# A change to a kernel

A Trainium2 kernel in raw Bass. Each change is traced through the code before it is run; then its result is given, and at the end why.

## The inputs

From the reference program:

~~~python
kernel_name = 'mk_early_fusion_d1_tok_img256_r4_ac461f'
~~~

The reference program's inputs, by name, type and shape:

~~~text
x: float32 [4, 64, 128, 64]
txt: float32 [4, 512, 64]
L0_tok_W: float32 [64, 1152]
L0_attn_ln_gamma: float32 [64]
L0_attn_ln_beta: float32 [64]
L0_attn_Wq: float32 [64, 64]
L0_attn_bq: float32 [64]
L0_attn_Wk: float32 [64, 64]
L0_attn_bk: float32 [64]
L0_attn_Wv: float32 [64, 64]
L0_attn_bv: float32 [64]
L0_attn_Wpos: float32 [64, 64]
L0_attn_u_bias: float32 [4, 16]
L0_attn_v_bias: float32 [4, 16]
L0_attn_Wout: float32 [64, 64]
L0_attn_bout: float32 [64]
L0_ffn_Wq_pk: float32 [64, 512]
L0_ffn_pk_keys: float32 [2, 64, 8, 32]
L0_ffn_Wq: float32 [64, 512]
L0_ffn_keys_table: float32 [32768, 64]
L0_ffn_values_table: float32 [32768, 64]
L0_ffn_Wo: float32 [512, 64]
~~~

## The kernel

This version passes the check below. Parts that the changes do not touch are left out, as marked.

~~~python
from contextlib import ExitStack
import numpy as np
import concourse.bass as bass
from concourse import mybir
F32 = mybir.dt.float32
U32 = mybir.dt.uint32
I32 = mybir.dt.int32
ALU = mybir.AluOpType
ACT = mybir.ActivationFunctionType
AX = mybir.AxisListType
P = 128
B, C, T, V = 4, 64, 128, 64
PATCH, STRIDE = 16, 8
NPATCH = (T + STRIDE - PATCH) // STRIDE + 1
FREQ = PATCH // 2 + 1
D = 64
TXT = 512
S = V * NPATCH + TXT
NT = S // P
NTOK = V * NPATCH // P
H1, DH1 = 4, 16
H2, DH2 = 8, 64
NKEY, TOPK, DKEY = 64, 16, 32
NKV = NKEY * NKEY
EPS = 1e-5
LOWEST = -3.0e38
BANK = 512
SPANS = [(r0, TOPK // (r0 + 1)) for r0 in range(TOPK)]
NCAND = sum(n for _, n in SPANS)
RING = 4
def shape_constants():
# ... lines 32 to 38 left out
    rot = np.stack([np.concatenate([f, g], 0) / root for a in (lo, up)
                    for f, g in ((np.cos(a), np.cos(a)), (-np.sin(a), np.sin(a)))], 1).astype(np.float32)
    rot = np.ascontiguousarray(rot.reshape(D, 4, NT, P).transpose(2, 0, 1, 3))
# ... lines 42 to 45 left out
    own = np.zeros((P, 3, H1), np.float32)
# ... lines 47 to 56 left out
SELECT_PARTS = 8
def steps(after=True):
    def select(t, *parts):
        return [("select", t, n) for n in parts]
    order = []
# ... lines 62 to 81 stand in the diff
    e = [("pk", t, h) for h in range(H2)]
    s = select(NT + 1, *range(SELECT_PARTS))
    tail = ([e[0], ("store", t - 1), ("mix", t, 3), ("kT", t, 1)] + select(NT, 7) +
            [e[1], ("mix", t, 4), e[2], ("mix", t, 5), ("kT", t, 2), e[3], ("mix", t, 6), e[4], ("mix", t, 7), s[0],
             e[5], ("kT", t, 3), s[1], e[6], s[2], ("mix", NT, 0), e[7], s[3], s[4], ("final", t), s[5],
             ("store", t), ("mix", NT, 1), s[6], s[7]])
    return order + [s for s in tail if after or s[1] < NT]
def opening():
    order = [("q", 0), ("rot", 0)] + [("rel", 0, h) for h in range(H1)]
    order += [("project", 0), ("ln", 0), ("norm", 0), ("q", 1), ("sim", 0)]
    s = [("select", 0, n) for n in range(SELECT_PARTS)]
    order += s[0:1] + [("rot", 1)] + s[1:4]
    for h in range(H1):
# ... lines 95 to 100 left out
def numbered(order):
    uses = {"scores": {}, "unit": {}, "turned": {}, "misc": {}, "output": {}}
    total = dict.fromkeys(uses, 0)
    def take(what, key, n=1):
        uses[what][key] = total[what]
        total[what] += n
    for step in order:
        kind, t = step[:2]
        if kind in ("rel", "pk"):
            for what in ("scores", "unit", "output"):
                take(what, step)
            take("turned", step, -(-tiles_of(step) // 4))
        elif kind in ("rot", "sim"):
            take("scores", step)
        elif kind in ("q", "kT"):
            take("misc", step)
        elif kind == "project":
            take("misc", ("ctxT", t))
            take("output", step)
        elif kind == "norm":
            for name in ("xT", "qT", "pkT"):
                take("misc", (name, t))
        elif kind == "final":
            take("misc", ("oT", t))
            take("output", step)
    return uses, total
def next_scores(order, n):
    for i in range(n + 1, len(order)):
        kind, t = order[i][:2]
        if kind in ("rel", "pk", "rot", "sim"):
            source = {"rot": ("q", t), "sim": ("norm", t), "pk": ("kT", t, order[i][-1] // 2)}.get(kind)
            return order[i] if source not in order[n + 1:i] else None
    return None
def program(nc, a, out):
    OPENING, BATCH, LAST = opening(), steps(), steps(after=False)
    opening_no, opening_total = numbered(OPENING)
    batch_no, batch_total = numbered(BATCH)
    last_no, _ = numbered(LAST)
# ... lines 139 to 148 left out
    with ExitStack() as ctx:
        def sb(name, shape, dt=F32):
            return ctx.enter_context(nc.sbuf_tensor(name, shape, dt))
        def sem(name):
            return ctx.enter_context(nc.semaphore(name))
        ps = ctx.enter_context(nc.psum_tensor("ps", [P, 8 * BANK], F32))
        S_ps = ps[:, 0:4 * BANK]
        X_ps = ps[:, 3 * BANK:4 * BANK]
        T_ps = [ps[:, (4 + i) * BANK:(5 + i) * BANK] for i in range(2)]
        O_ps = ps[:, 6 * BANK:7 * BANK]
        M_ps = ps[:, 7 * BANK:8 * BANK]
        REL_OUT, PK_OUT = O_ps[:, 192:256], O_ps[:, 256:320]
        kfeat = sb("kfeat", [P, S])
        xt = [sb(f"xt{i}", [D, P + 1]) for i in range(2)]
        h0 = [sb(f"h0{i}", [P, D]) for i in range(2)]
        v1 = sb("v1", [P, NT, D])
        kT = sb("kT", [P, H2 // 2, S])
        v2 = sb("v2", [P, NT, H2, DH2])
        union = sb("union", [P, 16384])
        xin = [union[:, i * T * V:(i + 1) * T * V] for i in range(2)]
# ... lines 169 to 172 left out
        rot_prod = sb("rot_prod", [D, 4 * H1 * P])
        sim = sb("sim", [P, 2 * H2, NKEY])
# ... lines 175 to 178 left out
        qfeat = union[:, 14336:15872]
        wq2 = sb("wq2", [D, P]); wk2 = sb("wk2", [D, P]); wv = sb("wv", [D, D]); wout = sb("wout", [D, D])
        wpos = sb("wpos", [D, 2, H1, D])
# ... lines 182 to 187 left out
        own = sb("own", [P, 3 * H1]); iota = sb("iota", [P, NCAND]); offs = sb("offs", [P, H2 * TOPK])
# ... lines 189 to 191 left out
        h0s = kT[:, 0, 768:1536].rearrange("p (t d) -> p t d", t=NT)
        vst = kT[:, 1, 768:1536].rearrange("p (t d) -> p t d", t=NT)
        kst = kT[D:P, 2, :]
        txts = v2[:, 8:, :, :].rearrange("p a b c -> p (a b c)")[:, 0:B * 4 * D].rearrange("p (b t d) -> p b t d", b=B, t=4)
        ln_n = kT[:, 0, 0:768].rearrange("p (t d) -> p t d", t=NT)
        ln_q = kT[:, 1, 0:768].rearrange("p (t d) -> p t d", t=NT)
        xTs = kT[0:D, 2, :]
        embT = kT[0:D, 3, 0:NTOK * P]
        stat = sb("stat", [P, 6, NT])
        tl_n = sb("tl_n", [P, 1, D]); tl_q = sb("tl_q", [P, 1, D])
        qq = sb("qq", [P, P + 1])
        rowmax = sb("rowmax", [P, 2]); rowsum = sb("rowsum", [P, 2]); rowinv = sb("rowinv", [P, 2])
        ctx1 = sb("ctx1", [P, D]); ctxT = sb("ctxT", [D, P]); x2T = sb("x2T", [D, P])
        h1 = [sb(f"h1{i}", [P, D]) for i in range(4)]
        q2T = [sb(f"q2T{i}", [P, 4, P]) for i in range(4)]
        pkT = union[:, 15872:16384].rearrange("p (a b) -> p a b", a=4)
        best = sb("best", [P, 16, TOPK]); best_i = sb("best_i", [P, 16, TOPK], U32)
        i1s = sb("i1s", [P, H2, TOPK])
        cand = sb("cand", [P, H2, NCAND])
        fin = sb("fin", [P, H2, TOPK]); fin_pos = sb("fin_pos", [P, H2, TOPK], U32)
# ... lines 212 to 215 left out
        k2 = sb("k2", [P, H2 // 2, 2 * DH2])
        ao = sb("ao", [P, H2 * DH2]); aoT = sb("aoT", [P, 4, P])
        outt = [sb(f"outt{i}", [P, D]) for i in range(2)]
        weights_in = sem("weights_in"); consts_set = sem("consts_set")
        wtok_made = sem("wtok_made"); wtok_out = sem("wtok_out"); wtok_in = sem("wtok_in"); w18_used = sem("w18_used")
        bias_made = sem("bias_made")
# ... lines 222 to 228 stand in the diff
        turned = sem("turned")
        turned_kept = sem("turned_kept")
        pv_ready = sem("pv_ready")
# ... lines 232 to 237 stand in the diff
        exp_asked = sem("exp_asked"); exp_made = sem("exp_made")
        index_ready = sem("index_ready")
        gathered = [sem(f"gathered{i}") for i in range(RING)]
        rows_free = sem("rows_free")
        k2_ready = sem("k2_ready"); pk_out = sem("pk_out")
        out_done = [sem(f"out_done{i}") for i in range(2)]
        xT_dram = nc.dram_tensor("xT_scratch", (D, B * S + 1), F32, kind="Internal").ap()
        h0_dram = nc.dram_tensor("h0_scratch", (B * S, D), F32, kind="Internal").ap()
        k_dram = nc.dram_tensor("k_scratch", (D, B * S), F32, kind="Internal").ap()
        v_dram = nc.dram_tensor("v_scratch", (B * S, D), F32, kind="Internal").ap()
        scratch = nc.dram_tensor("wtok_scratch", (PATCH, C, D), F32, kind="Internal").ap()
        small = [(wq2, "wq2"), (wk2, "wk2"), (wv, "wv"), (wout, "wout"), (wpos, "wpos"), (wqf, "wqf"), (wpk, "wpk"),
                 (bq2, "bq2"), (uv2, "uv2"), (bk2, "bk2"), (ident, "c_ident"), (upper, "c_upper"),
                 (seam, "c_seam"), (future, "c_future"), (own, "c_own"), (iota, "c_iota"), (offs, "c_offs"),
# ... lines 252 to 254 left out
        passed = sem("passed")
        def stand(eng):
            eng.sem_inc(passed, 1)
        block = ctx.enter_context(nc.Block())
        @block.sync
        def _(sp):
            for s in out_done:
                sp.sem_inc(s, 16)
            sp.dma_start(w18, a["w18"]).then_inc(weights_in, 16)
            for dst, name in small:
                sp.dma_start(dst[:], a[name]).then_inc(weights_in, 16)
            for dst, name in rowwise:
                sp.dma_start(dst[:], a[name].partition_broadcast(P)).then_inc(weights_in, 16)
            sp.dma_start(wo[:], a["wo"].rearrange("(q p) d -> p q d", p=P)).then_inc(weights_in, 16)
            sp.dma_start(kfeat[0:D, :], a["c_pe"]).then_inc(weights_in, 16)
            for b in range(B):
                sp.dma_start(txts[:, b], a["txt"][b].rearrange("(t p) d -> p t d", p=P)).then_inc(weights_in, 16)
            sp.wait_ge(consts_set, 1)
# ... lines 273 to 275 left out
            sp.wait_ge(wtok_made, 1)
            sp.dma_start(scratch.rearrange("p c d -> p (c d)"), wtok_p).then_inc(wtok_out, 16)
            sp.wait_ge(wtok_out, 16)
            for half in range(2):
                sp.dma_start(wtok[half * C:(half + 1) * C, :, :],
                             scratch[half * 8:(half + 1) * 8].rearrange("p c d -> c p d")).then_inc(wtok_in, 16)
            with sp.Fori(0, B // 2) as i:
                for par in range(2):
                    sp.wait_ge(tok_made, i * 2 + par + 1)
                    x = a["x"][bass.ds(i * 2 + par, 1)].rearrange("b c t v -> (b c) (t v)")
                    sp.dma_start(xin[par][0:C, :], x).then_inc(x_in[par], 16)
                    sp.dma_start(xin[par][C:2 * C, 0:(T - STRIDE) * V], x[:, STRIDE * V:]).then_inc(x_in[par], 16)
# ... lines 288 to 290 left out
            for s in (xT_stored, h0_stored, k_stored, v_stored):
                sp.wait_ge(s, B * 16)
            sp.wait_ge(pad_stored, 16)
            def load_tile(b, t):
                i = t % 2
                if not (isinstance(b, int) and t < 2 and b == 0):
                    sp.wait_ge(feat_ready, b * NT + t + 1)
                    sp.wait_ge(h0_used, b * NT + t - 1)
                sp.dma_start(rot[i][:], a["c_rot"][t % NT]).then_inc(rot_in[i], 16)
                sp.dma_start(xt[i][:], xT_dram[:, bass.ds(b * S + t * P, P + 1)]).then_inc(xt_in[i], 16)
                sp.dma_start(h0[i][:], h0_dram[bass.ds(b * S + t * P, P), :]).then_inc(h0_in[i], 16)
            def load_batch(b):
                sp.dma_start(kfeat[D:P, :], k_dram[:, bass.ds(b * S, S)]).then_inc(kv_in, 16)
                sp.dma_start(v1[:], v_dram[bass.ds(b * S, S), :].rearrange("(t p) d -> p t d", p=P)).then_inc(kv_in, 16)
            def store_tile(b, t, at):
                sp.wait_ge(output_free, at("output", ("final", t)) + 2)
                sp.dma_start(out[bass.ds(b, 1), t * P:(t + 1) * P, :].rearrange("b p d -> (b p) d"),
                             outt[t % 2][:]).then_inc(out_done[t % 2], 16)
            def walk_sp(order, b, at, parity):
                if order is OPENING:
                    load_batch(0)
                    for t in range(4):
                        load_tile(0, t)
                    return
                for t in range(NT):
# ... lines 316 to 318 left out
                    if t == NT - 3 and more:
                        sp.wait_ge(pv_ready, at("unit", ("rel", NT - 1, H1 - 1)) + 3)
# ... lines 321 to 326 left out
            for i in range(2):
                sp.wait_ge(out_done[i], 16 * (B * NT // 2) + 16)
        @block.gpsimd
        def _(pool):
            pool.wait_ge(consts_set, 1)
            pool.dma_start(xT_dram[:, B * S:B * S + 1], keys[0:D, 0, 200:201], allow_slow_non_contiguous=True).then_inc(pad_stored, 16)
            with pool.Fori(0, B) as b:
                pool.wait_ge(tok_kept, b + 2)
                pool.dma_start(h0_dram[bass.ds(b * S, S), :].rearrange("(t p) d -> p t d", p=P), h0s).then_inc(h0_stored, 16)
# ... lines 336 to 360 left out
        def _(pe):
            pe.wait_ge(weights_in, 16 * N_LOADS)
            for c in range(C * D // BANK):
                last = pe.matmul(ps[0:PATCH, c * BANK:(c + 1) * BANK], dft[:], w18[:, c * BANK:(c + 1) * BANK],
# ... lines 365 to 368 left out
            with pe.Fori(0, B // 2) as i:
                for par in range(2):
# ... lines 371 to 376 left out
                    for p in range(STRIDE):
                        for k in range(V // vs):
                            last = pe.matmul(ps[0:D, k * BANK:(k + 1) * BANK], wtok[:, p, :], xv[:, p, k * vs:(k + 1) * vs, :],
                                             start=(p == 0), stop=(p == STRIDE - 1))
                    last.then_inc(emb_made, 1)
                    pe.wait_ge(emb_kept, b + 1)
                    stand(pe)
                    for k in range(NTOK):
                        last = pe.transpose(ps[:, k * D:(k + 1) * D], embT[:, k * P:(k + 1) * P], ident[0:D, 0:D])
                    last.then_inc(tok_made, 1)
# ... lines 387 to 389 left out
                    for k in range(NT):
                        last = pe.transpose(ps[0:D, (2 + k // 4) * BANK + (k % 4) * P:(2 + k // 4) * BANK + (k % 4 + 1) * P],
                                            ln_n[:, k, :], ident[:])
                    last.then_inc(xT_made, 1)
                    pe.wait_ge(xT_kept, b + 1)
                    for c in range(3):
                        last = pe.matmul(ps[:, (5 + c) * BANK:(6 + c) * BANK], wk2[:], xTs[:, c * BANK:(c + 1) * BANK],
                                         start=True, stop=True)
                    last.then_inc(k_made, 1)
                    for k in range(NT):
                        last = pe.matmul(ps[:, 2 * BANK + k * D:2 * BANK + (k + 1) * D], xTs[:, k * P:(k + 1) * P], wv[:],
                                         start=True, stop=True)
                    last.then_inc(v_made, 1)
            pe.wait_ge(k_kept, B + 1)
            pe.wait_ge(v_kept, B + 1)
            def walk_pe(order, b, at, parity):
                def misc_slot(use, ahead=0):
                    pe.wait_ge(misc_kept, at("misc", use) + 1 + ahead)
                def score_slot(step):
                    pe.wait_ge(scores_free, at("scores", step) + 1)
                def output_slot(step, ahead=0):
                    pe.wait_ge(output_free, at("output", step) + 1 + ahead)
                def fill_rot(step):
                    t = step[1]
# ... lines 414 to 430 stand in the diff
                    score_slot(step)
                    seam_at = (t + 1) * P
                    for kind, lo, hi in ((0, 0, seam_at), (1, seam_at, S)):
                        c = lo
                        while c < hi:
# ... lines 436 to 443 left out
                    pe.matmul(X_ps[:, P:P + w], qfeat[:, q:q + P], kfeat[:, t * P:t * P + w],
                              start=True, stop=True).then_inc(scores_ready, 1)
                def fill_pk(step):
                    _, t, h = step
# ... lines 448 to 451 left out
                    for c in range(0, n, BANK):
                        e = min(n, c + BANK)
                        last = pe.matmul(S_ps[:, c:e], q2T[t % 4][p0:p0 + DH2, h // 2, :], kT[p0:p0 + DH2, h // 2, c:e],
                                         start=True, stop=True)
                    last.then_inc(scores_ready, 1)
                def fill_sim(step):
                    misc_slot(("pkT", step[1]), 1)
                    score_slot(step)
                    for q in range(4):
                        last = pe.matmul(S_ps[:, q * 4 * NKEY:(q + 1) * 4 * NKEY], pkT[:, q, :], keys[:, q, :],
                                         start=True, stop=True)
                    last.then_inc(scores_ready, 1)
                fill = {"rot": fill_rot, "rel": fill_rel, "pk": fill_pk, "sim": fill_sim}
                def turn(step):
                    tiles = tiles_of(step)
                    pe.wait_ge(scores_free, at("scores", step) + 2)
                    i = parity("unit", step)
                    for g in range(-(-tiles // 4)):
                        bank = T_ps[(parity("turned", step) + g) % 2]
                        pe.wait_ge(turned_kept, at("turned", step) + g + 1)
                        for j in range(4 * g, min(tiles, 4 * g + 4)):
                            last = pe.transpose(bank[:, (j % 4) * P:(j % 4 + 1) * P], probs[i][:, j * P:(j + 1) * P], ident[:])
                        last.then_inc(turned, 1)
                def weigh(step):
                    kind, t, h = step
# ... lines 477 to 479 left out
                    for j in range(tiles):
                        if j % 4 == 0:
                            pe.wait_ge(turned_kept, at("turned", step) + j // 4 + 3)
# ... lines 483 to 486 left out
                        last = pe.matmul(o, probsT[i][:, j * P:(j + 1) * P], val, start=(j == 0), stop=(j == tiles - 1))
                    last.then_inc(pv_ready, 1)
                def queries(t):
                    pe.wait_ge(xt_in[t % 2], b * (NT // 2) * 16 + 16 * (t // 2) + 16)
                    misc_slot(("q", t))
                    pe.matmul(M_ps[:, 0:P + 1], wq2[:], xt[t % 2][:], start=True, stop=True).then_inc(misc_ready, 1)
                def project(t):
                    output_slot(("rel", t, H1 - 1), 1)
                    misc_slot(("ctxT", t))
                    stand(pe)
                    pe.transpose(M_ps[0:D, 0:P], ctx1[:], ident[:]).then_inc(misc_ready, 1)
                    misc_slot(("ctxT", t), 1)
                    output_slot(("project", t))
                    stand(pe)
                    pe.matmul(REL_OUT, ctxT[:], wout[:], start=True, stop=True).then_inc(rel_out, 1)
                def norm(t):
                    pe.wait_ge(x2_ready, b * NT + t + 1)
                    misc_slot(("xT", t))
                    stand(pe)
                    pe.transpose(M_ps[0:D, 0:P], tl_n[:, 0, :], ident[:]).then_inc(misc_ready, 1)
                    for use, w in ((("qT", t), wqf), (("pkT", t), wpk)):
                        misc_slot(use)
                        for q in range(4):
                            last = pe.matmul(M_ps[:, q * P:(q + 1) * P], w[:, q * P:(q + 1) * P], x2T[:],
                                             start=True, stop=True)
                        last.then_inc(misc_ready, 1)
                def turn_keys(t, pair):
                    pe.wait_ge(k2_ready, b * (NT * 4) + t * 4 + pair + 1)
                    misc_slot(("kT", t, pair))
                    pe.transpose(M_ps[:, 0:P], k2[:, pair, :], ident[:]).then_inc(misc_ready, 1)
                def final(t):
                    output_slot(("pk", t, H2 - 1), 1)
                    misc_slot(("oT", t))
                    for q in range(4):
                        last = pe.transpose(M_ps[:, q * P:(q + 1) * P], ao[:, q * P:(q + 1) * P], ident[:])
                    last.then_inc(misc_ready, 1)
                    misc_slot(("oT", t), 1)
                    output_slot(("final", t))
                    for q in range(4):
                        last = pe.matmul(PK_OUT, aoT[:, q, :], wo[:, q, :], start=(q == 0), stop=(q == 3))
                    last.then_inc(pk_out, 1)
                other = {"q": queries, "project": project, "norm": norm, "kT": turn_keys, "final": final}
                filled = None
                for n, step in enumerate(order):
                    if step[0] in fill:
                        if filled is None:
                            fill[step[0]](step)
                        filled = next_scores(order, n)
                        if filled:
# ... lines 536 to 543 left out
        def _(act):
            act.sem_inc(scores_free, 1)
            act.sem_inc(turned_kept, 2)
            act.sem_inc(misc_kept, 1)
# ... lines 548 to 555 left out
            act.activation(wtok_p[:, 2048:4096], ps[0:PATCH, 2048:4096], ACT.Copy).then_inc(wtok_made, 1)
            with act.Fori(0, B) as b:
                act.wait_ge(emb_made, b + 1)
                act.activation(embT, ps[0:D, 0:NTOK * P], ACT.Copy).then_inc(emb_kept, 1)
                act.wait_ge(staged_free, b + 1)
                act.activation(h0s[:, NTOK:, :], txts[:, bass.ds(b, 1)].rearrange("p b t d -> p (b t) d"), ACT.Copy)
# ... lines 562 to 570 stand in the diff
                act.activation(kst, ps[D:P, 5 * BANK:8 * BANK], ACT.Identity,
                               bias=bk2[D:P, 0:1]).then_inc(k_kept, 1)
            def walk_act(order, b, at, parity):
                def copy_misc(use, dst, src, func=ACT.Copy, **kw):
                    act.wait_ge(misc_ready, at("misc", use) + 1)
                    act.activation(dst, src, func, **kw).then_inc(misc_kept, 1)
                def exps(step):
                    i, n = parity("unit", step), tiles_of(step) * P
                    act.wait_ge(max_ready, at("unit", step) + 1)
                    act.activation(probs[i][:, 0:n], S_ps[:, 0:n], ACT.Exp,
                                   bias=rowmax[:, i:i + 1], accum_out=rowsum[:, i:i + 1]).then_inc(scores_free, 1)
                def copy_turned(step):
                    i, tiles = parity("unit", step), tiles_of(step)
                    act.wait_ge(pv_ready, at("unit", step) + 1)
                    for g in range(-(-tiles // 4)):
                        bank = T_ps[(parity("turned", step) + g) % 2]
                        act.wait_ge(turned, at("turned", step) + g + 1)
                        w = min(tiles - 4 * g, 4) * P
                        act.activation(probsT[i][:, g * BANK:g * BANK + w], bank[:, 0:w], ACT.Copy).then_inc(turned_kept, 1)
                for step in order:
                    kind, t = step[:2]
                    if kind in ("rel", "pk"):
                        exps(step)
                        copy_turned(step)
                    elif kind == "q":
# ... lines 596 to 608 stand in the diff
                    elif kind == "select" and step[2] == 3:
                        act.wait_ge(exp_asked, b * NT + t + 1)
                        act.activation(fin[:], fin[:], ACT.Exp).then_inc(exp_made, 1)
                    elif kind == "kT":
                        copy_misc(step, kT[:, step[2], t % NT * P:(t % NT + 1) * P], M_ps[:, 0:P])
                    elif kind == "final":
                        copy_misc(("oT", t), aoT[:].rearrange("p a b -> p (a b)"), M_ps)
# ... lines 616 to 623 stand in the diff
                dve.drain()
                dve.tensor_tensor(dst, src, mean.unsqueeze(2).broadcast_to([P, n, D]), ALU.subtract)
                dve.drain()
                dve.tensor_tensor(sq, dst, dst, ALU.mult)
# ... lines 628 to 645 stand in the diff
            dve.sem_inc(v_kept, 1)
            dve.sem_inc(feat_ready, 2)
            dve.sem_inc(pv_ready, 2)
            dve.sem_inc(output_free, 1)
            dve.sem_inc(rows_free, RING)
            dve.wait_ge(weights_in, 16 * N_LOADS)
            dve.tensor_tensor(bquv[:], bq2[:], uv2[:], ALU.add).then_inc(bias_made, 1)
# ... lines 653 to 660 stand in the diff
                dve.wait_ge(v_made, b + 2)
                dve.tensor_tensor(vst,
                                  ps[:, 2 * BANK:2 * BANK + NT * D].rearrange("p (t d) -> p t d", t=NT),
                                  bv[:].unsqueeze(1).broadcast_to([P, NT, D]), ALU.add).then_inc(v_kept, 1)
            dve.memset(qfeat[0:D, 2 * H1 * P:3 * H1 * P], 0.0)
            def walk_dve(order, b, at, parity):
                def features(t):
# ... lines 668 to 680 stand in the diff
                                      r[:, :, 0, :], r[:, :, 1, :], ALU.add).then_inc(feat_ready, 1)
                def rel_max(t, h):
                    key = ("rel", t, h)
                    par = parity("unit", key)
                    dve.wait_ge(scores_ready, at("scores", key) + 1)
# ... lines 686 to 688 left out
                    dve.drain()
                    w = P + 1 if t + 1 < NT else P
                    dve.copy_predicated(S_ps[:, t * P:t * P + w], seam[:, 0:w], X_ps[:, P:P + w])
                    dve.drain()
                    dve.tensor_reduce(rowmax[:, par:par + 1], S_ps[:, 0:S], AX.X, ALU.max, negate=True).then_inc(max_ready, 1)
                def pk_max(t, h):
                    key = ("pk", t, h)
                    par = parity("unit", key)
                    dve.wait_ge(scores_ready, at("scores", key) + 1)
                    dve.tensor_tensor(S_ps[:, t * P:(t + 1) * P], S_ps[:, t * P:(t + 1) * P], future[:], ALU.add)
                    dve.drain()
                    dve.tensor_reduce(rowmax[:, par:par + 1], S_ps[:, 0:(t + 1) * P], AX.X, ALU.max,
                                      negate=True).then_inc(max_ready, 1)
                def normalise(key):
                    kind, t, h = key
                    par = parity("unit", key)
                    dve.wait_ge(pv_ready, at("unit", key) + 3)
                    dve.reciprocal(rowinv[:, par:par + 1], rowsum[:, par:par + 1])
                    dve.drain()
                    if kind == "rel":
                        ins = dve.tensor_scalar(ctx1[:, h * DH1:(h + 1) * DH1], O_ps[:, h * DH1:(h + 1) * DH1],
                                                rowinv[:, par:par + 1], None, ALU.mult)
                    else:
                        ins = dve.tensor_scalar(ao[:, h * DH2:(h + 1) * DH2], O_ps[:, D + par * DH2:D + (par + 1) * DH2],
                                                rowinv[:, par:par + 1], None, ALU.mult)
                    ins.then_inc(output_free, 1)
                def mix_rows(t, h):
                    n = t * H2 + h
                    g = rows[n % RING]
                    dve.wait_ge(gathered[n % RING], b * (NT * H2 // RING * TOPK * 16) + (n // RING + 1) * TOPK * 16)
                    dve.tensor_tensor(g, g, weight[t % 2][:, h, :].unsqueeze(2).broadcast_to([P, TOPK, 2 * DH2]), ALU.mult)
                    dve.drain()
                    gd = g.rearrange("p s d -> p d s")
                    dve.tensor_reduce(k2[:, h // 2, (h % 2) * DH2:(h % 2 + 1) * DH2], gd[:, 0:DH2, :], AX.X, ALU.add)
                    ins = dve.tensor_reduce(v2[:, t % NT, h, :], gd[:, DH2:2 * DH2, :], AX.X, ALU.add).then_inc(rows_free, 1)
                    if h % 2:
                        dve.drain().then_inc(k2_ready, 1)
                def after_attention(t):
                    dve.wait_ge(rel_out, b * NT + t + 1)
                    dve.tensor_tensor(tl_q[:, 0, :], REL_OUT, bout[:], ALU.add).then_inc(output_free, 1)
                    dve.drain()
# ... lines 730 to 736 stand in the diff
                        dve.wait_ge(scores_free, at("scores", ("sim", t)) + 2)
                        stand(dve)
                        for l in range(2 * H2):
                            dve.max(best[:, l, 0:8], sim[:, l, :])
                        dve.drain()
# ... lines 742 to 744 left out
                        dve.drain()
                    elif part == 1:
                        for l in range(2 * H2):
                            dve.max(best[:, l, 8:16], sim_rest[:, l, :])
                        dve.drain()
                        for l in range(2 * H2):
                            dve.max_index(best_i[:, l, 8:16], best[:, l, 8:16], sim_rest[:, l, :])
                        dve.drain()
# ... lines 753 to 755 left out
                        dve.drain()
                    elif part == 2:
# ... lines 758 to 768 left out
                        dve.drain()
                        for h in range(H2):
                            dve.max(fin[:, h, 0:8], cand[:, h, :])
                        dve.drain()
# ... lines 773 to 775 left out
                        dve.drain()
                    elif part == 3:
                        for h in range(H2):
                            dve.max(fin[:, h, 8:16], cand_rest[:, h, :])
                        dve.drain()
                        for h in range(H2):
                            dve.max_index(fin_pos[:, h, 8:16], fin[:, h, 8:16], cand_rest[:, h, :])
                        dve.drain()
                        dve.tensor_copy(fsum[:], fin[:, :, 0])
                        dve.drain()
# ... lines 786 to 795 left out
                    dve.drain()
                    m4 = match[:].rearrange("p (h k c) -> p h k c", h=2, k=TOPK)
                    dve.tensor_tensor(m4, m4, cand_i[:, hs, :].unsqueeze(2).broadcast_to([P, 2, TOPK, NCAND]), ALU.mult)
                    dve.drain()
                    dve.tensor_reduce(picked[:], m, AX.X, ALU.add)
                    dve.drain()
# ... lines 802 to 804 left out
                    dve.wait_ge(exp_made, b * NT + t + 1)
                    dve.tensor_reduce(fsum[:], fin[:], AX.X, ALU.add)
                    dve.drain()
                    dve.reciprocal(fsum[:], fsum[:])
                    dve.drain()
                    dve.tensor_tensor(weight[t % 2][:], fin[:], fsum[:].unsqueeze(2).broadcast_to([P, H2, TOPK]), ALU.mult)
                    dve.drain()
                def store(t):
                    dve.wait_ge(pk_out, b * NT + t + 1)
                    dve.wait_ge(out_done[t % 2], b * (NT // 2) * 16 + 16 * (t // 2) + 16)
                    dve.tensor_tensor(outt[t % 2][:], PK_OUT, h1[t % 4][:], ALU.add).then_inc(output_free, 1)
                other = {"rot": features, "ln": after_attention, "mix": mix_rows, "select": select, "store": store}
                waiting = []
                for step in order:
                    if step[0] in ("rel", "pk", "rot") and len(waiting) > 1:
                        normalise(waiting.pop(0))
                    if step[0] in ("rel", "pk"):
                        (rel_max if step[0] == "rel" else pk_max)(*step[1:])
                        waiting.append(step)
                    elif step[0] in ("project", "final"):
                        while waiting:
                            normalise(waiting.pop(0))
                    elif step[0] in other:
                        other[step[0]](*step[1:])
                while waiting:
                    normalise(waiting.pop(0))
            walk_batches(dve, walk_dve)
def kernel(**inputs):
    import concourse.bacc as bacc
    from concourse.bass_utils import run_bass_kernel_spmd
    i = {k: np.asarray(v) for k, v in inputs.items()}
    wpos = i["L0_attn_Wpos"]
# ... lines 837 to 865 left out
~~~

## The check

Each version is built for the chip and then run in the instruction-level simulator with its race detector on. The run must end, and the outputs must be finite and agree with the reference within bounds. A version can fail by a data race, a semaphore race, a deadlock, NaN or inf, wrong values, a read of memory that it has not written, or a refusal by the build. The simulator fills memory that was never written with NaN and refuses most reads of bytes that still belong to an earlier tile.

## Change 1, to the kernel above

~~~diff
--- before.py
+++ after.py
@@ -62,20 +62,20 @@
     for t in range(NT):
         if t == 0:
             row = [("rel", 2, 0), ("mix", 0, 2), ("rel", 2, 1), ("mix", 0, 3), ("kT", 0, 0), ("rel", 2, 2), ("mix", 0, 4),
-                   ("rel", 2, 3), ("kT", 0, 1), ("project", 2), ("ln", 2), ("norm", 2), ("q", 3), ("sim", 2), ("rot", 3)]
+                   ("rel", 2, 3), ("kT", 0, 1), ("project", 2), ("ln", 2), ("mix", 0, 5), ("norm", 2), ("q", 3), ("sim", 2),
+                   ("mix", 0, 6), ("kT", 0, 2), ("rot", 3)]
         else:
             early = [] if t == 1 else [("mix", t - 1, 3)]
             row = ([("rel", t + 2, 0), ("store", t - 2)] + early +
                    [("pk", t - 1, 0)] + (select(t, 7) if t > 1 else []) +
-                   [("rel", t + 2, 1)] + ([("kT", t - 1, 1), ("mix", t - 1, 4)] if t > 1 else [("mix", 0, 5)]) +
+                   [("rel", t + 2, 1)] + ([("kT", t - 1, 1), ("mix", t - 1, 4)] if t > 1 else []) +
                    [("pk", t - 1, 1)] + select(t + 1, 0) +
-                   [("rel", t + 2, 2), ("mix", t - 1, 5 if t > 1 else 6), ("pk", t - 1, 2)] + select(t + 1, 1, 2) +
-                   [("rel", t + 2, 3), ("kT", t - 1, 2)] + ([("mix", t - 1, 6)] if t > 1 else []) +
-                   [("pk", t - 1, 3), ("mix", t - 1, 7), ("project", t + 2),
+                   [("rel", t + 2, 2), ("mix", t - 1, 5 if t > 1 else 7), ("pk", t - 1, 2)] + select(t + 1, 1, 2) +
+                   [("rel", t + 2, 3)] + ([("kT", t - 1, 2), ("mix", t - 1, 6)] if t > 1 else []) +
+                   [("pk", t - 1, 3)] + ([("mix", t - 1, 7)] if t > 1 else []) + [("project", t + 2),
                     ("pk", t - 1, 4), ("ln", t + 2), ("kT", t - 1, 3), ("pk", t - 1, 5), ("mix", t, 0)] + select(t + 1, 3) +
-                   [("norm", t + 2), ("q", t + 3), ("pk", t - 1, 6), ("sim", t + 2)] + select(t + 1, 4, 5) +
-                   [("pk", t - 1, 7), ("mix", t, 1), ("rot", t + 3), ("final", t - 1), ("kT", t, 0)] + select(t + 1, 6) +
-                   [("mix", t, 2)])
+                   [("norm", t + 2), ("q", t + 3), ("pk", t - 1, 6), ("sim", t + 2)] + select(t + 1, 4, 5, 6) +
+                   [("pk", t - 1, 7), ("mix", t, 1), ("rot", t + 3), ("final", t - 1), ("mix", t, 2), ("kT", t, 0)])
         limit = NT + 3 if after else NT
         order += [s for s in row if 0 <= s[1] < limit]
     t = NT - 1
@@ -222,7 +222,6 @@
         x_in = [sem(f"x_in{i}") for i in range(2)]; emb_made = sem("emb_made"); emb_kept = sem("emb_kept"); tok_made = sem("tok_made"); tok_kept = sem("tok_kept")
         ln_made = sem("ln_made"); xT_made = sem("xT_made"); xT_kept = sem("xT_kept"); xT_stored = sem("xT_stored"); h0_stored = sem("h0_stored"); k_stored = sem("k_stored"); v_stored = sem("v_stored")
         pad_stored = sem("pad_stored"); staged_free = sem("staged_free"); kv_in = sem("kv_in"); h0_used = sem("h0_used"); h0_in = [sem(f"h0_in{i}") for i in range(2)]; k_made = sem("k_made"); k_kept = sem("k_kept"); v_made = sem("v_made"); v_kept = sem("v_kept")
-        var_ready = sem("var_ready"); dev_ready = sem("dev_ready")
         scores_ready = sem("scores_ready")
         scores_free = sem("scores_free")
         max_ready = sem("max_ready")
@@ -232,6 +231,7 @@
         misc_ready = sem("misc_ready")
         misc_kept = sem("misc_kept")
         feat_ready = sem("feat_ready")
+        key_half = sem("key_half")
         rot_in = [sem(f"rot_in{i}") for i in range(2)]; xt_in = [sem(f"xt_in{i}") for i in range(2)]
         output_free = sem("output_free")
         rel_out = sem("rel_out"); x2_ready = sem("x2_ready")
@@ -414,17 +414,16 @@
                     misc_slot(("q", t), 1)
                     score_slot(step)
                     stand(pe)
-                    for kind in range(2):
-                        for v in range(2):
-                            for h in range(H1):
-                                c = (kind * 2 + v) * BANK + h * P
-                                last = pe.matmul(S_ps[0:D, c:c + P], wpos[:, v, h, :], qq[0:D, kind:kind + P],
-                                                 start=True, stop=True)
+                    for v in range(2):
+                        for h in range(H1):
+                            c = (v * H1 + h) * 2 * P
+                            last = pe.matmul(S_ps[0:D, c:c + P + 1], wpos[:, v, h, :], qq[0:D, :], start=True, stop=True)
                     last.then_inc(scores_ready, 1)
                 def fill_rel(step):
                     _, t, h = step
                     if h == 0:
                         pe.wait_ge(feat_ready, b * NT + t + 3)
+                        pe.wait_ge(key_half, b * NT + t + 1)
                     t = t % NT
                     if h == 0 and t == 0:
                         pe.wait_ge(kv_in, b * 32 + (32 if order is OPENING else 64))
@@ -562,9 +561,6 @@
                 act.wait_ge(tok_made, b + 3)
                 act.activation(h0s[:, 0:NTOK, :].rearrange("p t d -> p (t d)"), ps[:, 0:NTOK * D],
                                ACT.Copy).then_inc(tok_kept, 1)
-                for k in range(2):
-                    act.wait_ge(var_ready, b * 2 + k + 1)
-                    act.activation(stat[:, 3, :], stat[:, 2, :], ACT.Sqrt).then_inc(dev_ready, 1)
                 act.wait_ge(xT_made, b + 2)
                 act.activation(xTs, ps[0:D, 2 * BANK:5 * BANK], ACT.Copy).then_inc(xT_kept, 1)
                 act.wait_ge(k_made, b + 1)
@@ -596,13 +592,18 @@
                         copy_misc(step, qq[:], M_ps[:, 0:P + 1], ACT.Identity, bias=bquv[:, 0:1])
                     elif kind == "project":
                         copy_misc(("ctxT", t), ctxT[:], M_ps[0:D, 0:P])
-                    elif kind == "ln":
-                        act.wait_ge(var_ready, b * NT + t + 1 + 2 * B)
-                        act.activation(stat[:, 3, 0:1], stat[:, 2, 0:1], ACT.Sqrt).then_inc(dev_ready, 1)
                     elif kind == "norm":
                         copy_misc(("xT", t), x2T[:], M_ps[0:D, 0:P])
                         copy_misc(("qT", t), q2T[t % 4][:].rearrange("p a b -> p (a b)"), M_ps, scale=DH2 ** -0.5)
                         copy_misc(("pkT", t), pkT.rearrange("p a b -> p (a b)"), M_ps)
+                    elif kind == "rot":
+                        act.wait_ge(scores_ready, at("scores", step) + 1)
+                        stand(act)
+                        for h in range(H1):
+                            ins = act.activation(qfeat[D:P, :].rearrange("p (k h i) -> p k h i", k=3, h=H1)[:, :, h, :],
+                                                 qq[D:P, 0:P].unsqueeze(1).broadcast_to([D, 3, P]), ACT.Copy,
+                                                 scale=own[D:P, h:h + 1])
+                        ins.then_inc(key_half, 1)
                     elif kind == "sim":
                         act.wait_ge(scores_ready, at("scores", step) + 1)
                         act.activation(sim[:].rearrange("p l k -> p (l k)"), S_ps[:, 0:1024], ACT.Copy).then_inc(scores_free, 1)
@@ -616,8 +617,10 @@
             walk_batches(act, walk_act)
         @block.vector
         def _(dve):
-            def layer_norm(src, dst, sq, n, asked):
-                mean, ssum, var, dev, inv, tmp = (stat[:, k, 0:n] for k in range(6))
+            stat_bits = stat[:].bitcast(I32)
+            def layer_norm(src, dst, sq, n):
+                mean, ssum, var, inv, tmp = (stat[:, k, 0:n] for k in (0, 1, 2, 4, 5))
+                half = stat_bits[:, 3, 0:n]
                 dve.tensor_reduce(ssum, src, AX.X, ALU.add)
                 dve.drain()
                 dve.tensor_scalar(mean, ssum, 1.0 / D, None, ALU.mult)
@@ -628,18 +631,21 @@
                 dve.drain()
                 dve.tensor_reduce(ssum, sq, AX.X, ALU.add)
                 dve.drain()
-                dve.tensor_scalar(var, ssum, 1.0 / D, EPS, ALU.mult, ALU.add).then_inc(var_ready, 1)
-                dve.wait_ge(dev_ready, asked)
-                dve.reciprocal(inv, dev)
-                dve.drain()
-                dve.tensor_tensor(tmp, inv, inv, ALU.mult)
-                dve.drain()
-                dve.tensor_tensor(tmp, tmp, var, ALU.mult)
-                dve.drain()
-                dve.tensor_scalar(tmp, tmp, -0.5, 1.5, ALU.mult, ALU.add)
-                dve.drain()
-                dve.tensor_tensor(inv, inv, tmp, ALU.mult)
-                dve.drain()
+                dve.tensor_scalar(var, ssum, 1.0 / D, EPS, ALU.mult, ALU.add)
+                dve.drain()
+                dve.tensor_scalar(half, stat_bits[:, 2, 0:n], 1, None, ALU.logical_shift_right)
+                dve.drain()
+                dve.tensor_scalar(stat_bits[:, 4, 0:n], half, -1.0, float(0x5f3759df), ALU.mult, ALU.add)
+                dve.drain()
+                for _ in range(3):
+                    dve.tensor_tensor(tmp, inv, inv, ALU.mult)
+                    dve.drain()
+                    dve.tensor_tensor(tmp, tmp, var, ALU.mult)
+                    dve.drain()
+                    dve.tensor_scalar(tmp, tmp, -0.5, 1.5, ALU.mult, ALU.add)
+                    dve.drain()
+                    dve.tensor_tensor(inv, inv, tmp, ALU.mult)
+                    dve.drain()
                 dve.tensor_tensor(dst, dst, inv.unsqueeze(2).broadcast_to([P, n, D]), ALU.mult)
                 dve.drain()
             dve.memset(keys[:], 0.0).then_inc(consts_set, 1)
@@ -653,8 +659,8 @@
             with dve.Fori(0, B) as b:
                 dve.wait_ge(tok_kept, b + 2)
                 dve.wait_ge(xT_made, b + 1)
-                layer_norm(h0s, ln_n, ln_q, NT, b * 2 + 1)
-                layer_norm(ln_n, ln_n, ln_q, NT, b * 2 + 2)
+                layer_norm(h0s, ln_n, ln_q, NT)
+                layer_norm(ln_n, ln_n, ln_q, NT)
                 dve.tensor_tensor(ln_n, ln_n, gamma[:].unsqueeze(1).broadcast_to([P, NT, D]), ALU.mult)
                 dve.drain()
                 dve.tensor_tensor(ln_n, ln_n, beta[:].unsqueeze(1).broadcast_to([P, NT, D]), ALU.add).then_inc(ln_made, 1)
@@ -668,13 +674,12 @@
                     dve.wait_ge(misc_kept, at("misc", ("q", t)) + 2)
                     dve.wait_ge(scores_ready, at("scores", ("rot", t)) + 1)
                     dve.wait_ge(rot_in[t % 2], b * (NT // 2) * 16 + 16 * (t // 2) + 16)
-                    dve.tensor_tensor(rot_prod[:].rearrange("p (k h i) -> p k h i", k=4, h=H1),
-                                      S_ps[0:D, :].rearrange("p (k h i) -> p k h i", k=4, h=H1),
-                                      rot[t % 2][:].unsqueeze(2).broadcast_to([D, 4, H1, P]),
-                                      ALU.mult).then_inc(scores_free, 1)
-                    dve.tensor_tensor(qfeat[D:P, :].rearrange("p (k i) -> p k i", i=P),
-                                      qq[D:P, 0:P].unsqueeze(1).broadcast_to([D, 3 * H1, P]),
-                                      own[D:P, :].unsqueeze(2).broadcast_to([D, 3 * H1, P]), ALU.mult)
+                    for kind in range(2):
+                        ins = dve.tensor_tensor(
+                            rot_prod[:, kind * 2 * H1 * P:(kind + 1) * 2 * H1 * P].rearrange("p (v h i) -> p v h i", v=2, h=H1),
+                            S_ps[0:D, :].rearrange("p (v h i) -> p v h i", v=2, h=H1)[:, :, :, kind:kind + P],
+                            rot[t % 2][:, 2 * kind:2 * kind + 2, :].unsqueeze(2).broadcast_to([D, 2, H1, P]), ALU.mult)
+                    ins.then_inc(scores_free, 1)
                     dve.drain()
                     r = rot_prod[:].rearrange("p (k v n) -> p k v n", k=2, v=2)
                     dve.tensor_tensor(qfeat[0:D, 0:2 * H1 * P].rearrange("p (k n) -> p k n", k=2),
@@ -730,7 +735,7 @@
                     dve.wait_ge(h0_in[t % 2], b * (NT // 2) * 16 + 16 * (t // 2) + 16)
                     dve.tensor_tensor(h1[t % 4][:], tl_q[:, 0, :], h0[t % 2][:], ALU.add).then_inc(h0_used, 1)
                     dve.drain()
-                    layer_norm(h1[t % 4][:].unsqueeze(1), tl_n[:], tl_q[:], 1, b * NT + t + 1 + 2 * B)
+                    layer_norm(h1[t % 4][:].unsqueeze(1), tl_n[:], tl_q[:], 1)
                     dve.drain().then_inc(x2_ready, 1)
                 def select(t, part):
                     if part == 0:
~~~

### Trace

**1. The diff, hunk by hunk.**
- H1, `steps`: `("mix",0,5)`, `("mix",0,6)` and `("kT",0,2)` move into row 0. Row 1 keeps only `("mix",0,7)`. `select(t+1,6)` moves forward beside parts 4 and 5. `("mix",t,2)` now precedes `("kT",t,0)`. Touched: `k2`, `k2_ready`, `rows`, `gathered`, the misc numbering.
- H2: `var_ready` and `dev_ready` are removed.
- H3: `key_half` is added.
- H4: `fill_rot` issues 8 matmuls of 129 columns into `S_ps[0:D]`. `fill_rel` waits on `key_half`.
- H5, H6a: the ScalarE `Sqrt` blocks are removed.
- H6b: ScalarE writes `qfeat[D:P]` from `qq[D:P]` with `scale=own[D:P, h:h+1]`, then increments `key_half`.
- H7, H8: `layer_norm` computes the inverse root on VectorE through an int32 view of `stat`.
- H9, H11: the calls lose one argument.
- H10: `features` reads `S_ps` in two strided products and no longer writes `qfeat[D:P]`.

**2. Mix and kT order (H1).** Batch order for tile 0: row 0 has mix 2, 3, kT 0, mix 4, kT 1, mix 5, mix 6, kT 2. Row 1 has mix 7 and later kT 3. `turn_keys` waits for `k2_ready >= t*4 + pair + 1`, and `mix_rows` raises it at odd h. Pair 2 needs mix 5, and pair 3 needs mix 7; both precede their kT. For t=5, row 5 ends mix 0, 1, 2, kT 0, and row 6 runs mix 3, kT 1, 4, 5, kT 2, 6, 7, kT 3. Every mix stays in ascending h, so the `gathered` counts hold.

In row 1, `("pk",0,2)` needs kT 1, `("pk",0,3)` the same, and `("pk",0,4)` kT 2, all from row 0. `("pk",0,6)` follows kT 3. `k2[:, pair]` is rewritten one tile later; the nearest case is `("mix",1,0)` against `("kT",0,0)`, a full row apart with pk waits between. Row 11 now ends `("mix",11,2), ("kT",11,0)`, and the tail's `e[0]` still follows. Misc numbers come from `numbered`, so they follow the new order.

**3. Select part 6 earlier.** Parts still run 0 to 6, with 7 in the next row. The body of parts 4 to 6, the GpSimd gather waits and the PE loop's tail are left out. On the printed lines, VectorE reaches part 6 before `("pk",t-1,7)` with no new cross-engine wait visible.

**4. Matmul placement (H4).** `c = (v*4+h)*256` gives 0, 256, ..., 1792. Each output spans c to c+128. Within a bank the offsets are 0–128 and 256–384, both below 512, so no output crosses a bank. The last ends at column 1920, inside `S_ps` (2048). `qq[0:D, :]` is 64×129, and all 129 columns are written by `copy_misc(step, qq[:], M_ps[:, 0:P+1])`. Each matmul has `start=True, stop=True`, so nothing accumulates.

**5. The reads in `features` (H10).** The view `(v h i)` with v=2, h=4 gives i=256, matching the 256 pitch. Kind 0 reads columns 0–127 and kind 1 reads 1–128, both inside the 129 written; the unwritten 129–255 are never read. Output column j corresponds to `qq` column j, so kind 1 reproduces `qq[0:D, 1:129]`. `rot[:, 2*kind:2*kind+2]` supplies index kind*2+v, the old k. `rot_prod` keeps its `(k v n)` layout. One PSUM input per instruction. `scores_free` sits on the second product; the Trainium skill's PSUM — Partial Sum Buffer calls the VectorE queue strict FIFO, and the two only read PSUM and write disjoint halves. The count per rot step remains one.

**6. Values of `qfeat[D:P]` (H6b).** The old code multiplied block (k,h) by `own[D:P, k*4+h]`. The new code uses `own[D:P, h]` for all three k. Is `own` equal across k? It is built as `np.zeros((P, 3, H1))` and filled in lines 47–56, which are left out. The operands are legal: partitions 64–127 on input, output and scale, an fp32 pointer scale, and SBUF only. The kernel already passes `scale` to a `Copy`, but as an immediate; the Trainium skill's ScalarE: Activation LUTs allows a per-partition pointer there. `own` is loaded under `weights_in`, and ScalarE's PSUM copies follow PE work that waited on it.

**7. Ordering of the ScalarE write.**
- Read after write on `qq`: ScalarE wrote `qq` with `misc_kept`. PE's `misc_slot(("q",t),1)` waits on that increment before `fill_rot`, and ScalarE waits on `scores_ready >= at("scores", step)+1`, raised by those matmuls. The chain orders it.
- Write after read on `qfeat[D:P]`: the earlier readers are the rel matmuls of the previous tile. They precede the rot matmuls on PE, and `score_slot(step)` waits on `scores_free` from earlier exps besides.
- Next `qq` overwrite: the copy for `("q",t+1)` comes on ScalarE after its own read. Between them stand `exps` of rel t, which wait on `max_ready`, downstream of PE's `key_half` wait.
- The four activations write disjoint h blocks; the increment rides on the last, as with the VectorE pair.

**8. `key_half` counts.** It starts at 0. Opening: rot 0 gives 1, and rel 0 waits 0+0+1=1. Rot 1 gives 2. Batch 0, rel 2 waits 3, which needs rot 2; the opening lines holding it are left out, but `feat_ready` (start 2, wait t+3) has the same offset per rot. Row 10 of batch 0: rel 12 waits 13, met by rot 12 from row 9. In batch 3, rel 11 waits 36+12=48, the last rot. The wait is met at exactly its value, since the next rot needs later PE work.

**9. Can the prefetch deadlock?** `next_scores` fills one step ahead. At `("rot",t+3)`, PE fills rot and then at once `fill_rel(t+3,0)`, waiting on `key_half`. ScalarE must first finish `copy_turned(("pk",t-1,7))`, which needs PE's `turn` of that step; that step lies earlier in the order and is handled before PE reaches the rot entry. `("final",t-1)` and `("kT",t,0)` come after rot on ScalarE, so they do not block it. In row 0, `("kT",0,2)` precedes rot 3: PE handles it before the rot entry, and `k2_ready` 3 comes from mix 5. In the opening, rot 1 follows sim 0's copy. No cycle forms.

**10. Removed waits (H2, H5, H6a).** The `var_ready`/`dev_ready` pair ordered only `stat`, now private to VectorE. The new `dve.drain()` after `var` replaces the same-engine ordering. ScalarE goes from the `tok_kept` copy to `wait_ge(xT_made, b+2)`, which still guards `xTs`. No printed use of either name remains.

**11. Inverse root (H8).** Columns 2, 3 and 4 are each written before being read, with drains. `var >= 1e-5` is positive. The shift is int32 to int32, a single bit operation. The second instruction converts int32 to fp32, computes 0x5f3759df − half and writes int32. For var=1: bits 0x3f800000, half 0x1fc00000, result 0x3f7759df ≈ 0.966. The Trainium skill's VectorE: DVE Perf Modes gives exactness only below 2^24; rounding near 2^30 costs up to 64 units of 2^23, negligible beside the 3.4% seed error. Newton steps give roughly 1.8e-3, 5e-6, then fp32 level. The result stays below 2^31.

**12. Forecast.** No printed line yields a certain fault. The open risks are a build objection to the int32 shift or the pointer-scaled `Copy`, then wrong values if `own` differs across k, then an unseen gather wait. The riskiest new access is ScalarE's write of `qfeat[D:P]`, closed by `act.wait_ge(scores_ready, ...)` before it and `pe.wait_ge(key_half, b*NT+t+1)` after it. A pass is expected.

Verdict before the run: it passes the check (chance of passing: 66 in 100).

### Result

The version passed the check.

## Why change 1 passed

A near version deadlocked:

~~~text
DeadlockException: Deadlock detected!
simulate(): machine quiescent with 10 timeline(s) still parked — deadlock:
  Core 0: PE waits for DVE, DVE waits for PE.
  The program has branches, so an instruction said to be still to come may never run.
  Core 0: PE is stuck at I-21387 (EventSemaphore, just before kernel.py:521): output_free (Sem144) is 552 and must be >= 553. DVE I-39834 (TensorScalarPtr, kernel.py:719) would add 1, but comes 5 instructions after I-39828, where DVE is stuck; 24 more instructions would add to it.
[cut]
~~~

From that version to this one (the hunks that bear on the fault; 13 others are left out):

~~~diff
--- before.py
+++ after.py
@@ -66,15 +66,15 @@
                    ("mix", 0, 6), ("kT", 0, 2), ("rot", 3)]
         else:
-            m = [("mix", t - 1, h) for h in range(H2)] if t > 1 else [None] * (H2 - 1) + [("mix", 0, H2 - 1)]
-            late = select(t, 6, 7) if t > 1 else [None, None]
-            row = ([("rel", t + 2, 0), m[2], ("final", t - 2), ("pk", t - 1, 0), ("store", t - 2), late[0],
-                    ("rel", t + 2, 1), m[3], m[3] and ("kT", t - 1, 1), ("pk", t - 1, 1), late[1],
-                    ("rel", t + 2, 2), m[4], ("pk", t - 1, 2)] + select(t + 1, 0) +
-                   [("rel", t + 2, 3), m[5], m[5] and ("kT", t - 1, 2), ("pk", t - 1, 3), m[6]] + select(t + 1, 1) +
-                   [("pk", t - 1, 4), m[7], ("project", t + 2), ("kT", t - 1, 3), ("pk", t - 1, 5), ("ln", t + 2),
-                    ("pk", t - 1, 6), ("mix", t, 0), ("norm", t + 2), ("q", t + 3)] + select(t + 1, 2) +
-                   [("pk", t - 1, 7), ("sim", t + 2)] + select(t + 1, 3, 4) +
-                   [("rot", t + 3), ("mix", t, 1), ("kT", t, 0)] + select(t + 1, 5))
-            row = [s for s in row if s]
+            early = [] if t == 1 else [("mix", t - 1, 3)]
+            row = ([("rel", t + 2, 0), ("store", t - 2)] + early +
+                   [("pk", t - 1, 0)] + (select(t, 7) if t > 1 else []) +
+                   [("rel", t + 2, 1)] + ([("kT", t - 1, 1), ("mix", t - 1, 4)] if t > 1 else []) +
+                   [("pk", t - 1, 1)] + select(t + 1, 0) +
+                   [("rel", t + 2, 2), ("mix", t - 1, 5 if t > 1 else 7), ("pk", t - 1, 2)] + select(t + 1, 1, 2) +
+                   [("rel", t + 2, 3)] + ([("kT", t - 1, 2), ("mix", t - 1, 6)] if t > 1 else []) +
+                   [("pk", t - 1, 3)] + ([("mix", t - 1, 7)] if t > 1 else []) + [("project", t + 2),
+                    ("pk", t - 1, 4), ("ln", t + 2), ("kT", t - 1, 3), ("pk", t - 1, 5), ("mix", t, 0)] + select(t + 1, 3) +
+                   [("norm", t + 2), ("q", t + 3), ("pk", t - 1, 6), ("sim", t + 2)] + select(t + 1, 4, 5, 6) +
+                   [("pk", t - 1, 7), ("mix", t, 1), ("rot", t + 3), ("final", t - 1), ("mix", t, 2), ("kT", t, 0)])
         limit = NT + 3 if after else NT
         order += [s for s in row if 0 <= s[1] < limit]
@@ -829,8 +827,8 @@
                         (rel_max if step[0] == "rel" else pk_max)(*step[1:])
                         waiting.append(step)
+                    elif step[0] in ("project", "final"):
+                        while waiting:
+                            normalise(waiting.pop(0))
                     elif step[0] in other:
-                        heads = {"ln": "rel", "store": "pk"}.get(step[0])
-                        while (heads, step[1]) in [w[:2] for w in waiting]:
-                            normalise(waiting.pop(0))
                         other[step[0]](*step[1:])
                 while waiting:
~~~

The fragile place is PE's wait in `final`, `output_slot(("pk", t, H2 - 1), 1)`. Only VectorE's `normalise` of head 7 meets it. By the code, `normalise` lags: one entry is popped per rel, pk or rot step, and only when `len(waiting) > 1`.

The near version ordered `("final", t - 2), ("pk", t - 1, 0), ("store", t - 2)` and, before the end of the walk, flushed `waiting` only at ln or store, until that tile's rel or pk heads were out. In the last batch `limit = NT` drops rot 12 and rel 12, so pk (8,6) and (8,7) are both still waiting at final 8. VectorE pops (8,6), then waits in `pk_max` for scores (9,0). PE had not prefetched them, because `("kT", 9, 0)` lay between, so it fills them only after `final`.

The message gives the cycle: PE needs `output_free` 553 at 552, and the increment comes 5 instructions after VectorE's stop. It names no tile. The counts fit final 8 of the last batch if only `normalise` raises `output_free` in the near version (that hunk is left out; in the printed code `store` and `after_attention` raise it too): 553 is 1 + 48×4 rel heads + 45×8 pk heads, and the 24 further increments equal tiles 9 to 11 times 8 heads.

This version drops the same steps. What protects it is `elif step[0] in ("project", "final"): while waiting: normalise(waiting.pop(0))`, which needs only PV matmuls that PE issues before `final`. Also, in the rows store now precedes the next pk, though the flush at `final` does not depend on it. The int32 root and the pointer-scaled `Copy` on a chip: not run.

The trace in hindsight. Steps 7 to 9 covered the new `key_half` hand-over; none walked `steps(after=False)` or `final`'s `output_free` wait.

Step 2, "the nearest case is `("mix",1,0)` against `("kT",0,0)`", is false: `("kT",1,0)` ends row 1 and `("mix",2,0)` falls inside row 2, ordered through pk (1,0).

Step 9, "At `("rot",t+3)`, PE fills rot", is false: `("q",t+3)` comes earlier, so `next_scores` returns rot already at `("pk",t-1,7)`.

Steps 3, 6 and 8 rested on left-out lines. The pass settles that the build accepts the shift and the pointer scale, that `own[D:P, h:h + 1]` gives values within bounds, and that the gather waits do not hang in the simulator.

To carry over. When a shared step order is rearranged and one engine defers work until later steps arrive, walk the filtered last-batch order too. For each cross-engine wait, check that the deferred increment is issued before that engine waits for work that the waiter issues only after this wait.
